# Gated graph network over 3125 nodes with dense adjacency matrix products

A Trainium2 kernel in raw Bass, and a series of changes to it. Each change is traced through the code, then its result is given.

The kernel builds a dense F16 adjacency in `adj` from one-hot products over 196 windows of 16 nodes, then runs graph convolutions and neighbour-mean layers as matmuls against it, with batch and layer norms between them. Edge gates are computed in 104 blocks of 512 edges, stored to `G_d`, and read back in a late phase together with the gathered source embeddings in `E1_d` and destination rows from `HV_d`. Each engine has its own instruction stream in one block: sync moves data, gpsimd makes keys and gathers, vector and scalar do elementwise work, and the tensor engine writes PSUM. Large buffers such as `big`, `H`, `S` and `wreg` are reused from phase to phase through overlapping views. Only named semaphores order the engines, with thresholds inside the loops written as functions of the loop index, and two parities double-buffer most streams.

## The inputs

The reference program's inputs, by name, type and shape:

~~~text
x: float32 [3125, 48]
src: int32 [53125]
dst: int32 [53125]
edge_attr_40: float32 [53125, 40]
edge_weight: float32 [53125]
node_type_119: int32 [3125]
node_vec: float32 [3125]
L0_gnn_timestep: float32 [1]
L0_gnn_Wtm: float32 [128, 128]
L0_gnn_btm: float32 [128]
L0_gnn_W_in: float32 [48, 144]
L0_gnn_b_in: float32 [144]
L0_gnn_g_in: float32 [144]
L0_gnn_be_in: float32 [144]
L0_gnn_Wt1: float32 [128, 432]
L0_gnn_bt1: float32 [432]
L0_gnn_Wc1: float32 [144, 432]
L0_gnn_bc1: float32 [432]
L0_gnn_g1: float32 [432]
L0_gnn_be1: float32 [432]
L0_gnn_Wt2: float32 [128, 144]
L0_gnn_bt2: float32 [144]
L0_gnn_Wc2: float32 [432, 144]
L0_gnn_bc2: float32 [144]
L0_gnn_g2: float32 [144]
L0_gnn_be2: float32 [144]
L0_gnn_W_out: float32 [144, 48]
L0_gnn_b_out: float32 [48]
L0_gnn_g_out: float32 [48]
L0_gnn_be_out: float32 [48]
L1_gnn_W_self1: float32 [48, 48]
L1_gnn_W_neigh1: float32 [48, 48]
L1_gnn_b1: float32 [48]
L1_gnn_W_self2: float32 [48, 48]
L1_gnn_W_neigh2: float32 [48, 48]
L1_gnn_b2: float32 [48]
L3_gnn_W1: float32 [48, 40]
L3_gnn_b1: float32 [48]
L3_gnn_W2: float32 [48, 48]
L3_gnn_b2: float32 [48]
L3_gnn_emb: float32 [119, 32]
L3_gnn_adaptW: float32 [32, 32]
L3_gnn_gamma: float32 [48]
L3_gnn_beta: float32 [48]
~~~

## The kernel

This version passes the check below. Parts that the changes do not touch are left out, as marked.

~~~python
from contextlib import ExitStack
import numpy as np
import concourse.bass as bass
from concourse import mybir
F32 = mybir.dt.float32
F16 = mybir.dt.float16
I32 = mybir.dt.int32
ALU = mybir.AluOpType
ACT = mybir.ActivationFunctionType
AX = mybir.AxisListType.X
N, E, C, RBF, NEL, GD = 3125, 53125, 48, 40, 119, 32
P = 128
NT = -(-N // P)
NP = NT * P
TAIL = N - (NT - 1) * P
C3, C9 = 3 * C, 9 * C
C2P = 2 * C
EPS = 1e-5
LOW = 4096.0
WIN = 16
NWIN = -(-N // WIN)
NC = NWIN * WIN
CODE = 64
WCH = 4
NCHUNK = 4 * (-(-E // 512))
EP = NCHUNK * P
NB = NCHUNK // 4
QT = [6, 6, 6, 7]
QCOL = [0, 768, 1536, 2304]
QW = [768, 768, 768, NC - 2304]
QMAX = max(QW)
SW = 7 * P
M2, M3 = 4, 2
R2, R3 = C9 // M2, C3 // M3
HALF = NC // 2
SC = 7
SCW = NC // SC
HROW = 80
def two_pi_parts():
    a = 6.28125
    b = float(np.float32(2 * np.pi - a))
    return a, b, float(2 * np.pi - a - b)
def build(nc, d, out):
    with ExitStack() as ctx:
        def sb(name, shape, dt):
            return ctx.enter_context(nc.sbuf_tensor(name, shape, dt))
        def sem(name):
            return ctx.enter_context(nc.semaphore(name))
        adj = sb("adj", [P, NT, NC], F16)
        big = sb("big", [P, 3600], F32)
        H = sb("H", [P, 7200], F16)
        S = sb("S", [P, 3, SW], F32)
        X = sb("X", [P, NT, C], F32)
# ... lines 54 to 63 left out
        comb = sb("comb", [P, C], F32)
        pidx = sb("pidx", [P, 1], F32)
        half = sb("half", [P, 1], F32)
        cols = sb("cols", [P, 31], F32)
# ... lines 68 to 70 left out
        e1ix = sb("e1ix", [P, 2, 2], I32)
        ps = ctx.enter_context(nc.psum_tensor("ps", [P, 8, 512], F32))
        G_d = nc.dram_tensor("gate_edges", [NB, P, 4 * C], F32, kind="Internal").ap()
        E1_d = nc.dram_tensor("emb_src_edges", [NB, P, 4 * GD], F32, kind="Internal").ap()
        TN1_d = nc.dram_tensor("emb_nodes", [NP, GD], F32, kind="Internal").ap()
        HV_d = nc.dram_tensor("hv_nodes", [NP, HROW], F32, kind="Internal").ap()
        DI_d = nc.dram_tensor("dinv_row", [NP], F32, kind="Internal").ap()
        R2_d = nc.dram_tensor("relu2", [R2, M2, NC], F32, kind="Internal").ap()
        R3_d = nc.dram_tensor("relu3", [R3, M3, NC], F32, kind="Internal").ap()
        ID_d = nc.dram_tensor("identity", [P, P], F16, kind="Internal").ap()
        bigC3 = big[:, :].rearrange("p (t f) -> p t f", f=C3)
        hA = big[:, 0:1200].rearrange("p (t f) -> p t f", f=C)
        hT = big[:, 1200:2400].rearrange("p (t f) -> p t f", f=C)
        hY = big[:, 2400:3600].rearrange("p (t f) -> p t f", f=C)
        H1 = H[:, 0:2400].rearrange("p (t g h f) -> p t g h f", g=1, h=2, f=C)
        H3 = H[:, :].rearrange("p (t g h f) -> p t g h f", g=3, h=2, f=C)
        Hf = H[:, :].bitcast(F32)
        HfC3 = Hf.rearrange("p (t f) -> p t f", f=C3)
        Hf1 = Hf[:, 0:1200].rearrange("p (t f) -> p t f", f=C)
# ... lines 90 to 103 left out
        tw = wreg[:, 1020:1040]
        ident16 = wreg[:, 1040:1104].bitcast(F16)
        iota16 = wreg[:, 1104:1168].bitcast(F16)
        dst_i = big[:, 0:NCHUNK].bitcast(I32)
        src_i = big[:, NCHUNK:2 * NCHUNK].bitcast(I32)
# ... lines 109 to 111 left out
        cw = big[:, 5 * NCHUNK:6 * NCHUNK]
        wtab = big[:, 2496:2496 + NWIN]
        key = big[:, 2692:2692 + 24].rearrange("p (b t k) -> p b t k", b=2, t=3)
        c0i = big[0:1, 2716:2716 + NWIN].bitcast(I32)
        c0f = big[0:1, 2912:2912 + NWIN]
        gst = big[:, 3108:3108 + 384].rearrange("p (b f) -> p b f", b=2)
        last_i = big[0:104, 3492:3496].bitcast(I32)
# ... lines 119 to 122 left out
        iota_w = H[:, 4224:4624]
        cmp_w = Hf[0:104, 2320:2320 + NWIN * 4].rearrange("p (g w) -> p g w", g=4)
        attr = Sflat[0:RBF, 0:1024].rearrange("p (b e) -> p b e", b=2)
        silu = Sflat[0:C + 1, 1024:2048].rearrange("p (b e) -> p b e", b=2)
# ... lines 127 to 142 left out
        lm = af[:, o1 + 1544:o1 + 1928].rearrange("p (b k f) -> p b k f", b=2, k=4)
        lmh = af[:, o1 + 1928:o1 + 2312].bitcast(F16).rearrange("p (b k h f) -> p b k h f", b=2, k=4, h=2)
        lix = af[:, o1 + 2320:o1 + 2328].bitcast(I32).rearrange("p (b k) -> p b k", b=2)
        aggS = af[:, o1 + 2400:o1 + 2400 + NP]
# ... lines 147 to 149 left out
        CB = {}
# ... lines 151 to 155 left out
        def col(nm, rows=P):
            a, w = CB[nm]
            return cols[0:rows, a:a + w]
        names = """in_small in_edges in_types in_x in_cw tables_tt tables_T t_onehot t_mm t_evac tn_stored
            consts ones_row c0_cmp c0_sum c0_ready keys_prep dve_step act_step pool_step
            t_emb t_mm1 t_rel t_mm2 bias_ready t_r
            key_ready onehots_built win_done win_evac
            attr_in0 attr_in1 z_done silu_done gate_done g_evac gstored0 gstored1 cw_ready
            pool_passed deg_h deg_mm deg_row deg_tr deg_col dinv_stored dinv_in
            var_ready std_ready h_scaled h_hi h_res h_ready spmm_done spmm_evac
            n1_done n1_evac nq_done nq_evac fe_done fe_evac r_stored bn_read
            bn_in bn_mm bn_cent bn_sq bn_aff
            w0_in w1_in w1_ready w2_in w3_in w4_in w5_in w6_in w7_in fold_t fold_mm fold_w ring0 ring1 ring2 ring3
            cv_done cv_evac tr_done tr_evac self_done self_evac
            ident_ready ident_kept flip_done flip_evac adj_i adj_noi adj_t e1_in0 e1_in1 e1_got0 e1_got1 e1_st0 e1_st1
            hv_ready hv_stored late_in lcw_ready l_in0 l_in1 l_got0 l_got1 l_msg l_hi l_res l_lo l_oh l_mm
            agg_evac agg_mm tot_in tot_mm out_ready out_done relu_in relu_out padz ln_x""".split()
        s = {n: sem(n) for n in names}
        class Chain:
            def __init__(self, eng, semaphore):
                self.eng, self.sem, self.n = eng, semaphore, 0
            def __call__(self, instruction):
                self.n += 1
                instruction.then_inc(self.sem, 1)
                self.eng.wait_ge(self.sem, self.n)
        block = ctx.enter_context(nc.Block())
        GCN_FEATURE = (1, 2)
        GROUPS = [1, 3, 3, 1, 1, 1, 1, 1]
        UNIT0 = [4 * sum(GROUPS[:i]) for i in range(9)]
        NODE_ORDER = {3: 0, 4: 1, 5: 2, 6: 3, 7: 4}
        FE0 = {1: 0, 2: 4 * 2 * M2}
        def quarter_used(eng, i, q):
            if i == 0:
                eng.wait_ge(s["n1_done"], sum(QT[:q + 1]))
            elif i in GCN_FEATURE:
                eng.wait_ge(s["fe_done"], FE0[i] + 2 * (M2 if i == 1 else M3) * (q + 1))
            else:
                eng.wait_ge(s["nq_done"], 4 * NODE_ORDER[i] + q + 1)
        def bc(ap, n):
            return ap.broadcast_to(n)
        @block.sync
        def _(sp):
            def pb(name, n=P):
                return d[name][None, :].broadcast_to([n, d[name].shape[0]])
# ... lines 200 to 202 left out
                     (col("btm"), d["btm"][:, None]), (col("freq"), d["freq"][:, None]),
                     (col("tstep"), d["timestep"][None, :].broadcast_to([P, 1])), (nvec[:, :], d["node_vec"])]
            for nm, r in (("bc1", R2), ("bt1", R2), ("g1", R2), ("be1", R2),
                          ("bc2", R3), ("bt2", R3), ("g2", R3), ("be2", R3)):
                small.append((col(nm, r), d[nm]))
            for o, i in small:
                sp.dma_start(o, i).then_inc(s["in_small"], 16)
            sp.dma_start(typ[0:NEL, :], d["node_type"][None, :].broadcast_to([NEL, NP])).then_inc(s["in_types"], 16)
            sp.dma_start(X[:, :, :], d["x"].rearrange("(t p) f -> p t f", p=P)).then_inc(s["in_x"], 16)
            sp.wait_ge(s["ident_ready"], 1)
            sp.dma_start(ID_d, ident16).then_inc(s["ident_kept"], 16)
            sp.wait_ge(s["t_evac"], 4)
            sp.dma_start(TN1_d.rearrange("(t p) f -> p t f", p=P), tn[:, :, 0:GD]).then_inc(s["tn_stored"], 16)
            sp.dma_start(HV_d[:, C:HROW].rearrange("(t p) f -> p t f", p=P), tn[:, :, GD:2 * GD]).then_inc(s["tn_stored"], 16)
            sp.dma_start(dst_i, d["dst"]).then_inc(s["in_edges"], 16)
            sp.dma_start(src_i, d["src"]).then_inc(s["in_edges"], 16)
            sp.dma_start(last_i, d["dst"][P - 1:P, :].rearrange("o (p g) -> (o p) g", g=4)).then_inc(s["in_edges"], 16)
            sp.dma_start(cw, d["edge_weight"]).then_inc(s["in_cw"], 16)
            sp.wait_ge(s["padz"], 1)
            def load_attr(b, par):
                sp.wait_ge(s["silu_done"], b + 1)
                sp.dma_start(attr[:, par, :], d["edge_attr"][:, bass.ds(b * 512, 512)]).then_inc(s[f"attr_in{par}"], 16)
            def store_gate(b, par):
                sp.wait_ge(s["g_evac"], b + 3)
                sp.dma_start(G_d[bass.ds(b, 1), :, :].rearrange("o p f -> (o p) f"), gst[:, par, :]).then_inc(s[f"gstored{par}"], 16)
            with sp.Fori(0, NB // 2) as i:
                load_attr(i * 2, 0)
                load_attr(i * 2 + 1, 1)
                store_gate(i * 2, 0)
                store_gate(i * 2 + 1, 1)
            sp.wait_ge(s["deg_tr"], 1)
            sp.wait_ge(s["gstored0"], 16 * (NB // 2))
            sp.wait_ge(s["gstored1"], 16 * (NB // 2))
            w = wreg
            for o, i in ((w[0:C, 0:C3], d["W_in"]), (w[C:C2P, 0:C3], d["W_in"]), (w[:, C3:2 * C3], pb("b_in")),
# ... lines 238 to 242 left out
            def dinv_quarter(i, q):
                k = 4 * (i - 1) + q
                if k:
                    sp.wait_ge(s["spmm_evac"], UNIT0[i] + 3 * q)
                sp.dma_start(dinv_q[:, 0:QW[q]], DI_d[None, QCOL[q]:QCOL[q] + QW[q]].broadcast_to([P, QW[q]])).then_inc(s["dinv_in"], 16)
            def store_relu(i, q, dram, rows, m):
                k0 = FE0[i] + 2 * m * (q + 1)
                sp.wait_ge(s["fe_evac"], k0)
                sp.dma_start(dram[:, :, QCOL[q]:QCOL[q] + QW[q]], rst[0:rows, 0:m, 0:QW[q]]).then_inc(s["r_stored"], 16)
# ... lines 252 to 281 left out
            ring_tiles(2, R3_d, R3, M3)
            sp.wait_ge(s["bn_aff"], 2)
            for k, nm in enumerate(("W_self1", "W_neigh1", "sb1", "W_self2", "W_neigh2", "sb2")):
                if nm[0] == "s":
                    sp.dma_start(w[:, C * k:C * k + C], pb(nm)).then_inc(s["w4_in"], 16)
                else:
                    sp.dma_start(w[0:C, C * k:C * k + C], d[nm]).then_inc(s["w4_in"], 16)
                    if "neigh" in nm:
                        sp.dma_start(w[C:C2P, C * k:C * k + C], d[nm]).then_inc(s["w4_in"], 16)
            sp.wait_ge(s["ident_kept"], 16)
            sp.dma_start(ident16, ID_d).then_inc(s["w4_in"], 16)
            sp.wait_ge(s["nq_evac"], 20)
            for k, nm in enumerate(("gamma", "beta")):
                sp.dma_start(w[:, 512 + C * k:512 + C * k + C], pb(nm)).then_inc(s["w6_in"], 16)
            sp.dma_start(ldst, d["dst"]).then_inc(s["late_in"], 16)
            sp.dma_start(lsrc_i, d["src"]).then_inc(s["late_in"], 16)
            sp.dma_start(lcw, d["edge_weight"]).then_inc(s["late_in"], 16)
            sp.wait_ge(s["hv_ready"], 1)
            sp.dma_start(HV_d[:, 0:C].rearrange("(t p) f -> p t f", p=P), hT).then_inc(s["hv_stored"], 16)
            sp.wait_ge(s["e1_st0"], 16 * NB)
            sp.wait_ge(s["e1_st1"], 16 * NB)
            def load_late(b, par):
                sp.wait_ge(s["l_msg"], b + 1)
                sp.dma_start(lg[:, par, :, :].rearrange("p k f -> p (k f)"), G_d[bass.ds(b, 1), :, :].rearrange("o p f -> (o p) f")).then_inc(s[f"l_in{par}"], 16)
                sp.dma_start(le[:, par, :, :].rearrange("p k f -> p (k f)"), E1_d[bass.ds(b, 1), :, :].rearrange("o p f -> (o p) f")).then_inc(s[f"l_in{par}"], 16)
            with sp.Fori(0, NB // 2) as i:
                load_late(i * 2, 0)
                load_late(i * 2 + 1, 1)
# ... lines 310 to 315 left out
        def _(pool):
            g = nc.gpsimd
            step = Chain(pool, s["pool_step"])
            g.iota(pidx[:, :], [[0, 1]], base=0, channel_multiplier=1, allow_small_or_imprecise_dtypes=True).then_inc(s["consts"], 1)
            g.iota(iota16, [[1, P]], base=0, channel_multiplier=0, allow_small_or_imprecise_dtypes=True).then_inc(s["consts"], 1)
            pool.wait_ge(s["t_evac"], 4)
            g.iota(iota_w, [[CODE, NT], [1, WIN]], base=0, channel_multiplier=0, allow_small_or_imprecise_dtypes=True).then_inc(s["consts"], 1)
            g.iota(wtab, [[WIN, NWIN]], base=0, channel_multiplier=0, allow_small_or_imprecise_dtypes=True).then_inc(s["consts"], 1)
            pool.wait_ge(s["consts"], 4)
            pool.wait_ge(s["keys_prep"], 1)
            pool.wait_ge(s["c0_ready"], 1)
            def window_keys(w, par):
                pool.wait_ge(s["onehots_built"], w + 1)
                c0 = pool.value_load(c0i[0:1, bass.ds(w, 1)], min_val=0, max_val=NCHUNK - WCH)
                g.tensor_tensor(key[:, par, 1, :], dst_f[:, bass.ds(c0, WCH)], bc(wtab[:, bass.ds(w, 1)], [P, WCH]),
                                ALU.subtract).then_inc(s["pool_step"], 1)
                g.tensor_copy(key[:, par, 2, :], lo_f[:, bass.ds(c0, WCH)])
                pool.wait_ge(s["pool_step"], w * 2 + 1)
                pool.sem_inc(s["pool_passed"], 1)
                g.tensor_scalar(key[:, par, 1, :], key[:, par, 1, :], float(WIN), -1.0, ALU.min, ALU.max).then_inc(s["pool_step"], 1)
                pool.wait_ge(s["pool_step"], w * 2 + 2)
                g.tensor_tensor(key[:, par, 0, :], key[:, par, 1, :], hi_f[:, bass.ds(c0, WCH)], ALU.add).then_inc(s["key_ready"], 1)
            with pool.Fori(0, NWIN // 2) as i:
                window_keys(i * 2, 0)
                window_keys(i * 2 + 1, 1)
            def gather_src(b, par):
                turn = (b - par) * 8
                pool.wait_ge(s[f"e1_st{par}"], turn)
                pool.dma_start(e1ix[:, par, :], d["src"][:, bass.ds(b * 2, 2)]).then_inc(s[f"e1_in{par}"], 16)
                pool.wait_ge(s[f"e1_in{par}"], turn + 16)
                pool.sem_inc(s["pool_passed"], 1)
                for k in range(2):
                    g.indirect_dma_start(out=e1st[:, par, k, :], out_offset=None, in_=TN1_d,
                                         in_offset=bass.IndirectOffsetOnAxis(ap=e1ix[:, par, k:k + 1], axis=0)).then_inc(s[f"e1_got{par}"], 16)
            pool.wait_ge(s["tn_stored"], 32)
            with pool.Fori(0, NB) as i:
                gather_src(i * 2, 0)
                gather_src(i * 2 + 1, 1)
                for par in range(2):
                    pool.wait_ge(s[f"e1_got{par}"], i * 32 + 32)
                    pool.dma_start(E1_d[bass.ds(i, 1), :, 2 * GD * par:2 * GD * par + 2 * GD].rearrange("o p f -> (o p) f"),
                                   e1st[:, par, :, :].rearrange("p k f -> p (k f)")).then_inc(s[f"e1_st{par}"], 16)
            pool.wait_ge(s["nq_evac"], 20)
            g.iota(iota_n, [[1, NC]], base=-(NC // 2), channel_multiplier=0, allow_small_or_imprecise_dtypes=True).then_inc(s["consts"], 1)
            pool.wait_ge(s["hv_stored"], 16)
            pool.wait_ge(s["late_in"], 48)
            def gather_dst(b, par):
                pool.wait_ge(s["l_msg"], b + 1)
                g.tensor_copy(lix[:, par, :], ldst[:, bass.ds(b * 4, 4)]).then_inc(s["pool_step"], 1)
                pool.wait_ge(s["pool_step"], b + (2 * NWIN + 1))
                pool.sem_inc(s["pool_passed"], 1)
                for k in range(4):
                    g.indirect_dma_start(out=lh[:, par, k, :], out_offset=None, in_=HV_d,
                                         in_offset=bass.IndirectOffsetOnAxis(ap=lix[:, par, k:k + 1], axis=0)).then_inc(s[f"l_got{par}"], 16)
            with pool.Fori(0, NB // 2) as i:
                gather_dst(i * 2, 0)
                gather_dst(i * 2 + 1, 1)
        @block.vector
        def _(dve):
            v = nc.vector
            step = Chain(dve, s["dve_step"])
            dve.sem_inc(s["onehots_built"], 2)
            dve.sem_inc(s["g_evac"], 2)
            step(v.memset(w1t[:, C:P], 0.0))
            dve.wait_ge(s["consts"], 2)
            step(v.tensor_scalar(half[:, :], pidx[:, :], float(C), 1.0 / LOW - 1.0, ALU.is_ge, ALU.mult))
            step(v.tensor_scalar(half[:, :], half[:, :], 1.0, None, ALU.add))
            step(v.tensor_scalar(sq[:, 0:C], iota16[:, 0:C], pidx[:, 0:1], None, ALU.is_equal))
            step(v.tensor_scalar(sq[:, C:C + 1], pidx[:, :], -float(C), None, ALU.add))
            step(v.tensor_scalar(comb[:, :], iota16[:, 0:C], sq[:, C:C + 1], None, ALU.is_equal))
            step(v.tensor_tensor(comb[:, :], comb[:, :], sq[:, 0:C], ALU.add))
            step(v.tensor_scalar(comb[:, :], comb[:, :], half[:, 0:1], None, ALU.mult))
            v.tensor_scalar(ident16, iota16, pidx[:, 0:1], None, ALU.is_equal).then_inc(s["ident_ready"], 1)
            dve.wait_ge(s["in_small"], 16 * 22)
            A, B, D = two_pi_parts()
            ang, kk, r, ph = tw[:, 0:1], tw[:, 1:2], tw[:, 2:3], tw[:, 3:4]
            step(v.tensor_tensor(ang, col("tstep"), col("freq"), ALU.mult))
            step(v.tensor_scalar(ph, pidx[:, :], 64.0, float(np.pi / 2), ALU.is_ge, ALU.mult))
            step(v.tensor_tensor(kk, ang, ph, ALU.add))
            step(v.tensor_scalar(kk, kk, float(1 / (2 * np.pi)), 12582912.0, ALU.mult, ALU.add))
            step(v.tensor_scalar(kk, kk, -12582912.0, None, ALU.add))
            step(v.scalar_tensor_tensor(r, kk, -A, ang, ALU.mult, ALU.add))
# ... lines 398 to 413 left out
            dve.wait_ge(s["in_types"], 16)
            v.tensor_scalar(onehot_t[0:NEL, :], typ[0:NEL, :], pidx[0:NEL, 0:1], None, ALU.is_equal).then_inc(s["t_onehot"], 1)
            for j in range(4):
                n = min(8, NT - 8 * j)
# ... lines 418 to 426 left out
            dve.wait_ge(s["c0_sum"], 1)
            step(v.tensor_scalar(c0f, ps[0:1, 3, 0:NWIN], float(NCHUNK - WCH), None, ALU.min))
            v.tensor_copy(c0i, c0f).then_inc(s["c0_ready"], 1)
            step(v.tensor_copy(dst_f, dst_i))
# ... lines 431 to 451 left out
            def window_onehots(w, par):
                dve.wait_ge(s["key_ready"], w + 1)
                dve.wait_ge(s["win_done"], w + 1)
                for k in range(WCH):
                    v.tensor_scalar(mov[:, par, k, :], iota_w, key[:, par, 0, k:k + 1], None, ALU.is_equal)
                    last = v.tensor_scalar(sta[:, par, k, :], iota16, key[:, par, 2, k:k + 1], None, ALU.is_equal)
                last.then_inc(s["onehots_built"], 1)
            def gate_out(b, par):
                dve.wait_ge(s["gate_done"], b + 3)
                dve.wait_ge(s[f"gstored{par}"], (b - par) * 8)
                v.tensor_tensor(gst[:, par, :].rearrange("p (k f) -> p k f", k=4), ps[:, 4 + par, 0:4 * C].rearrange("p (k f) -> p k f", k=4),
                                bc(cw[:, bass.ds(b * 4, 4)].unsqueeze(2), [P, 4, C]), ALU.mult).then_inc(s["g_evac"], 1)
            with dve.Fori(0, NWIN // 4) as i:
                window_onehots(i * 4, 0)
                window_onehots(i * 4 + 1, 1)
                gate_out(i * 2, 0)
                window_onehots(i * 4 + 2, 0)
                window_onehots(i * 4 + 3, 1)
                gate_out(i * 2 + 1, 1)
            with dve.Fori(NWIN // 4, NB // 2) as i:
                gate_out(i * 2, 0)
                gate_out(i * 2 + 1, 1)
            dve.wait_ge(s["win_evac"], NWIN + 2)
            def diagonal(op):
                last = NC - P * (NT - 1)
                for t in range(NT):
                    wd = min(P, NC - P * t)
                    i = v.tensor_tensor(adj[0:wd, t, P * t:P * t + wd], adj[0:wd, t, P * t:P * t + wd], ident16[0:wd, 0:wd], op)
                return i
            diagonal(ALU.add).then_inc(s["adj_i"], 1)
            v.memset(ones16, 1.0).then_inc(s["deg_h"], 1)
            dve.wait_ge(s["gstored0"], 16 * (NB // 2))
            dve.wait_ge(s["gstored1"], 16 * (NB // 2))
            dve.wait_ge(s["deg_mm"], 1)
            dve.wait_ge(s["key_ready"], NWIN)
            for c in range(SC):
                i = v.tensor_copy(degrow[:, c * SCW:(c + 1) * SCW], ps[0:1, c, 0:SCW])
# ... lines 489 to 496 left out
            def sqrt_of(a, n, rows=P):
                nsq[0] += 1
                v.tensor_copy(sq[0:rows, 0:n], a).then_inc(s["var_ready"], 1)
                dve.wait_ge(s["std_ready"], nsq[0])
# ... lines 501 to 504 left out
            def layernorm(out_h, tmp, gamma=None, beta=None, src=None):
                src = X[:, :, :] if src is None else src
                step(v.tensor_reduce(stat[:, 0, :], src, AX, ALU.add))
                step(v.tensor_scalar(stat[:, 0, :], stat[:, 0, :], 1.0 / C, None, ALU.mult))
                step(v.tensor_tensor(out_h, src, bc(stat[:, 0, :].unsqueeze(2), [P, NT, C]), ALU.subtract))
                step(v.tensor_tensor(tmp, out_h, out_h, ALU.mult))
                step(v.tensor_reduce(stat[:, 1, :], tmp, AX, ALU.add))
                step(v.tensor_scalar(stat[:, 1, :], stat[:, 1, :], 1.0 / C, EPS, ALU.mult, ALU.add))
                sqrt_of(stat[:, 1, :], NT)
                step(v.reciprocal(stat[:, 1, :], sq[:, 0:NT]))
                step(v.tensor_tensor(out_h, out_h, bc(stat[:, 1, :].unsqueeze(2), [P, NT, C]), ALU.mult))
                if gamma is None:
                    step(v.tensor_scalar(out_h, out_h, 0.0, None, ALU.max))
            nsplit = [0]
            def split(val, hview, scale=None):
                k = nsplit[0] = nsplit[0] + 1
                shape = list(val.shape)
                if scale is None:
                    dve.sem_inc(s["h_scaled"], 1)
                else:
                    v.tensor_tensor(val, val, bc(scale[:, :].unsqueeze(2), shape), ALU.mult).then_inc(s["h_scaled"], 1)
                    dve.wait_ge(s["h_scaled"], k)
                dve.wait_ge(s["h_hi"], k)
                if hview.shape[2] == 1:
                    v.tensor_tensor(val, val, hview[:, :, 0, 0, :], ALU.subtract).then_inc(s["h_res"], 1)
                else:
                    for gi in range(3):
                        i = v.tensor_tensor(val[:, :, C * gi:C * gi + C], val[:, :, C * gi:C * gi + C], hview[:, :, gi, 0, :], ALU.subtract)
                    i.then_inc(s["h_res"], 1)
            def rows_of(region, k, w):
                return region[:, k * w:(k + 1) * w]
            def bn_nodes(k, val, F, gB, bB):
                dve.wait_ge(s["bn_mm"], 2 * k + 1)
                step(v.tensor_scalar(sq[:, 0:F], ps[:, 4, 0:F], 1.0 / N, None, ALU.mult))
                v.tensor_tensor(val, val, bc(sq[:, 0:F].unsqueeze(1), [P, NT, F]), ALU.subtract).then_inc(s["bn_cent"], 1)
                dve.wait_ge(s["bn_cent"], k + 1)
                dve.wait_ge(s["bn_mm"], 2 * k + 2)
                step(v.tensor_scalar(sq[:, 0:F], ps[:, 5, 0:F], 1.0 / N, EPS, ALU.mult, ALU.add))
                nsq[0] += 1
                dve.sem_inc(s["var_ready"], 1)
                dve.wait_ge(s["std_ready"], nsq[0])
                step(v.reciprocal(sq[:, 0:F], sq[:, 0:F]))
                step(v.tensor_tensor(sq[:, 0:F], sq[:, 0:F], gB, ALU.mult))
                step(v.tensor_tensor(val, val, bc(sq[:, 0:F].unsqueeze(1), [P, NT, F]), ALU.mult))
                step(v.tensor_tensor(val, val, bc(bB.unsqueeze(1), [P, NT, F]), ALU.add))
                step(v.tensor_scalar(val, val, 0.0, None, ALU.max))
                dve.sem_inc(s["bn_aff"], 1)
# ... lines 552 to 631 left out
            def node_quarters(i, fn):
                for q in range(4):
                    k = 4 * NODE_ORDER[i] + q
                    dve.wait_ge(s["nq_done"], k + 1)
                    n, t0 = QT[q], 6 * q
                    fn(ps[:, 4 + q % 2, 0:n * C].rearrange("p (t f) -> p t f", f=C), t0, n)
                    dve.sem_inc(s["nq_evac"], 1)
            def out_conv(p_, t0, n):
                step(v.tensor_tensor(hY[:, t0:t0 + n, :], p_, bc(dinv[:, t0:t0 + n].unsqueeze(2), [P, n, C]), ALU.mult))
                step(v.tensor_tensor(hY[:, t0:t0 + n, :], hY[:, t0:t0 + n, :], bc(wreg[:, C3:C3 + C].unsqueeze(1), [P, n, C]), ALU.add))
            node_quarters(3, out_conv)
            bn_nodes(1, hY, C, wreg[:, C3 + C:C3 + 2 * C], wreg[:, C3 + 2 * C:C3 + 3 * C])
            step(v.tensor_tensor(X[:, :, :], X[:, :, :], hY, ALU.add))
            dve.wait_ge(s["w4_in"], 144)
            step(diagonal(ALU.subtract))
            dve.sem_inc(s["adj_noi"], 1)
            step(v.tensor_scalar(wreg[0:C2P, C:2 * C], wreg[0:C2P, C:2 * C], half[0:C2P, 0:1], None, ALU.mult))
            step(v.tensor_scalar(wreg[0:C2P, 4 * C:5 * C], wreg[0:C2P, 4 * C:5 * C], half[0:C2P, 0:1], None, ALU.mult))
            step(v.tensor_copy(wreg[:, 288:416], ident16))
            dve.sem_inc(s["w1_ready"], 1)
            def self_term(layer, bB):
                for j in range(7):
                    k = 7 * layer + j
                    n = min(4, NT - 4 * j)
                    dve.wait_ge(s["tr_done"], k + 1)
                    v.tensor_copy(Sflat[0:C, (k % 2) * 512:(k % 2) * 512 + n * P], ps[0:C, 4 + k % 2, 0:n * P]).then_inc(s["tr_evac"], 1)
                    dve.wait_ge(s["self_done"], k + 1)
                    v.tensor_tensor(hY[:, 4 * j:4 * j + n, :], ps[:, 6 + k % 2, 0:n * C].rearrange("p (t f) -> p t f", f=C),
                                    bc(bB.unsqueeze(1), [P, n, C]), ALU.add).then_inc(s["self_evac"], 1)
                dve.wait_ge(s["self_evac"], 7 * layer + 7)
            def sage(dst, relu):
                def fn(p_, t0, n):
                    a = hT[:, t0:t0 + n, :]
                    step(v.tensor_tensor(a, p_, bc(rdeg[:, t0:t0 + n].unsqueeze(2), [P, n, C]), ALU.mult))
                    step(v.tensor_tensor(a, a, hY[:, t0:t0 + n, :], ALU.add))
                    if relu:
                        step(v.tensor_scalar(dst[:, t0:t0 + n, :], a, 0.0, None, ALU.max))
                    else:
                        step(v.tensor_tensor(dst[:, t0:t0 + n, :], dst[:, t0:t0 + n, :], a, ALU.add))
                return fn
            layernorm(hA, hT)
            dve.sem_inc(s["ln_x"], 1)
            self_term(0, wreg[:, 2 * C:3 * C])
            split(hA, H1)
            step(v.memset(Sflat[:, :], 0.0))
            dve.sem_inc(s["padz"], 1)
            node_quarters(4, sage(hA, True))
            dve.sem_inc(s["ln_x"], 1)
            self_term(1, wreg[:, 5 * C:6 * C])
            split(hA, H1)
            step(v.memset(Sflat[:, :], 0.0))
            dve.sem_inc(s["padz"], 1)
            node_quarters(5, sage(X, False))
            FL = [(a, b) for a in range(NT) for b in range(a + 1)]
            layernorm(hA, hT)
            dve.wait_ge(s["flip_evac"], len(FL))
            v.tensor_copy(H[:, 0:P], bc(ones16[:, 0:1], [P, P])) if False else None
            step(v.memset(H[:, 0:4], 1.0))
            nv = H[:, 8:8 + 4 * NT].rearrange("p (t k) -> p t k", k=4)
            step(v.memset(H[:, 8:8 + 4 * NT], 1.0))
            step(v.tensor_copy(nv[:, :, 1], nvec[:, :]))
            step(v.tensor_tensor(stat[:, 0, :], nvec[:, :], nv[:, :, 1], ALU.subtract))
            step(v.tensor_scalar(nv[:, :, 2], stat[:, 0, :], LOW, None, ALU.mult))
            dve.sem_inc(s["tot_in"], 1)
            dve.wait_ge(s["tot_mm"], 1)
            tr3 = big[0:4, 1200:1200 + NC] if False else Sflat[0:4, 0:SC * 384]
# ... lines 698 to 703 left out
            step(v.memset(rtot[:, :], 1.0))
            for r, a in ((P, slice(0, NT - 1)), (64, slice(NT - 1, NT))):
                step(v.tensor_scalar(stat[0:r, 1, a], totp[0:r, a, 0], 1.0, None, ALU.add))
                step(v.tensor_copy(stat[0:r, 0, a], totp[0:r, a, 1]))
                step(v.scalar_tensor_tensor(rtot[0:r, a], totp[0:r, a, 2], 1.0 / LOW, stat[0:r, 0, a], ALU.mult, ALU.add))
            step(v.tensor_scalar(rtot[:, :], rtot[:, :], 1e-8, None, ALU.max))
            step(v.reciprocal(rtot[:, :], rtot[:, :]))
            sqrt_of(stat[:, 1, :], NT)
            step(v.reciprocal(dinv[:, :], sq[:, 0:NT]))
            diagonal(ALU.add).then_inc(s["adj_t"], 1)
            step(v.memset(Sflat[:, :], 0.0))
            dve.sem_inc(s["padz"], 1)
            split(hA, H1, dinv)
            def light(dst, add):
                def fn(p_, t0, n):
                    a = hT[:, t0:t0 + n, :]
                    step(v.tensor_tensor(a, p_, bc(dinv[:, t0:t0 + n].unsqueeze(2), [P, n, C]), ALU.mult))
                    if add:
                        step(v.tensor_tensor(dst[:, t0:t0 + n, :], dst[:, t0:t0 + n, :], a, ALU.add))
                    else:
                        step(v.tensor_copy(dst[:, t0:t0 + n, :], a))
# ... lines 725 to 734 left out
            dve.wait_ge(s["consts"], 5)
            dve.sem_inc(s["l_msg"], 2)
            dve.sem_inc(s["l_res"], 2)
            base = step.n
            def message(b, par, first):
# ... lines 740 to 744 left out
                for k in range(2):
                    v.tensor_scalar(ohn[:, par, k, :], iota_n, lsrc[:, bass.ds(b * 4 + k, 1)], None, ALU.is_equal)
                dve.wait_ge(s["dve_step"], n0 + 1)
                v.tensor_reduce(la[:, par, :], ldot[:, par, :, :], AX, ALU.add).then_inc(s["dve_step"], 1)
# ... lines 749 to 754 left out
                for k in range(2, 4):
                    ins = v.tensor_scalar(ohn[:, par, k, :], iota_n, lsrc[:, bass.ds(b * 4 + k, 1)], None, ALU.is_equal)
                dve.wait_ge(s["l_hi"], b + 1)
                v.tensor_tensor(lm[:, par, :, :], lm[:, par, :, :], lmh[:, par, :, 0, :], ALU.subtract).then_inc(s["l_res"], 1)
            with dve.Fori(0, NB // 2) as i:
                message(i * 2, 0, False)
                message(i * 2 + 1, 1, False)
            step.n = base + 4 * NB
            dve.wait_ge(s["agg_mm"], 4)
            step(v.tensor_copy(hT, Hf1)) if False else None
# ... lines 765 to 779 left out
        def _(act):
# ... lines 781 to 788 left out
            def evac_window(w, par):
                act.wait_ge(s["win_done"], w + 3)
                a.activation(adj[:, :, bass.ds(w * WIN, WIN)], ps[:, par, 0:NT * WIN].rearrange("p (s x) -> p s x", x=WIN),
                             ACT.Copy).then_inc(s["win_evac"], 1)
            def gate_silu(b, par):
                act.wait_ge(s["z_done"], b + 1)
                act.wait_ge(s["gate_done"], b + 1)
                a.activation(silu[0:C, par, :], ps[0:C, 2 + par, :], ACT.Silu, bias=b1c).then_inc(s["silu_done"], 1)
# ... lines 797 to 807 left out
            def sqrt_served(n, rows=P):
                nsq[0] += 1
                act.wait_ge(s["var_ready"], nsq[0])
                a.activation(sq[0:rows, 0:n], sq[0:rows, 0:n], ACT.Sqrt).then_inc(s["std_ready"], 1)
            nsplit = [0]
            def split(val, hview):
                k = nsplit[0] = nsplit[0] + 1
                act.wait_ge(s["h_scaled"], k)
                gs = hview.shape[2]
                for gi in range(gs):
                    ins = a.activation(hview[:, :, gi, 0, :], val[:, :, C * gi:C * gi + C], ACT.Copy)
                ins.then_inc(s["h_hi"], 1)
                act.wait_ge(s["h_res"], k)
                for gi in range(gs):
                    ins = a.activation(hview[:, :, gi, 1, :], val[:, :, C * gi:C * gi + C], ACT.Copy, scale=LOW)
                ins.then_inc(s["h_ready"], 1)
# ... lines 824 to 832 left out
            def bn_square(k, val, out_sq):
                act.wait_ge(s["bn_cent"], k + 1)
                a.activation(out_sq, val, ACT.Square).then_inc(s["bn_sq"], 1)
                sqrt_served(val.shape[2])
# ... lines 837 to 873 left out
            FL = [(x, y) for x in range(NT) for y in range(x + 1)]
            for k, (x, y) in enumerate(FL):
                act.wait_ge(s["flip_done"], k + 1)
                bank = 4 + k % 4
                wx, wy = min(P, NC - P * x), min(P, NC - P * y)
                pb_ = ps[:, bank, 0:P].bitcast(F16)
                if x != y:
                    a.activation(adj[0:wx, x, P * y:P * y + wy], pb_[0:wx, 0:wy], ACT.Copy)
                a.activation(adj[0:wy, y, P * x:P * x + wx], pb_[0:wy, P:P + wx], ACT.Copy).then_inc(s["flip_evac"], 1)
            sqrt_served(NT)
            split(hA, H1)
# ... lines 885 to 891 left out
            def parts(b, par):
                act.wait_ge(s["l_msg"], b + 3)
                act.wait_ge(s["l_mm"], b + 1)
                a.activation(lmh[:, par, :, 0, :], lm[:, par, :, :], ACT.Copy).then_inc(s["l_hi"], 1)
                act.wait_ge(s["l_res"], b + 3)
                a.activation(lmh[:, par, :, 1, :], lm[:, par, :, :], ACT.Copy, scale=LOW).then_inc(s["l_lo"], 1)
            with act.Fori(0, NB // 2) as i:
                parts(i * 2, 0)
                parts(i * 2 + 1, 1)
            act.wait_ge(s["l_mm"], NB + 2)
            for c in range(SC):
                ins = a.activation(aggS[0:C2P, c * SCW:(c + 1) * SCW], ps[0:C2P, c, 0:SCW], ACT.Copy)
# ... lines 904 to 906 left out
        def _(pe):
# ... lines 908 to 941 left out
            def gate_hidden(b, par):
                pe.wait_ge(s[f"attr_in{par}"], (b - par) * 8 + 16)
                pe.wait_ge(s["silu_done"], b + 1)
                mm(ps[:, 2 + par, :], w1t, attr[:, par, :], start=True, stop=True).then_inc(s["z_done"], 1)
# ... lines 946 to 960 left out
            with pe.Fori(NWIN // 4, NB // 2) as i:
# ... lines 962 to 964 left out
                gate_product(i * 2 + 1, 1)
            pe.wait_ge(s["g_evac"], NB + 2)
            pe.wait_ge(s["adj_i"], 1)
            pe.wait_ge(s["deg_h"], 1)
            for t in range(NT):
# ... lines 970 to 1062 left out
            def node_tiles(i, q, wv):
                k = 4 * NODE_ORDER[i] + q
                pe.wait_ge(s["spmm_evac"], UNIT0[i] + q + 1)
                if k >= 2:
                    pe.wait_ge(s["nq_evac"], k - 1)
                for j in range(QT[q]):
                    ins = mm(ps[:, 4 + q % 2, C * j:C * j + C], S[0:C2P, q % 2, P * j:P * j + P], wv, start=True, stop=True)
                ins.then_inc(s["nq_done"], 1)
            def node_conv(i, wv):
                for q in range(4):
                    spmm(i, q, 0, H1)
                    if q:
                        node_tiles(i, q - 1, wv)
                node_tiles(i, 3, wv)
            node_conv(3, comb[0:C2P, :])
            bn_sums(1, hY, Hf1, C, s["nq_evac"], 4)
            def self_product(layer, wv):
                pe.wait_ge(s["ln_x"], layer + 1)
                if layer == 0:
                    pe.wait_ge(s["w1_ready"], 5)
                idf = wreg[:, 288:416]
                for j in range(7):
                    k = 7 * layer + j
                    n = min(4, NT - 4 * j)
                    if k >= 2:
                        pe.wait_ge(s["self_evac"], k - 1)
                    for t in range(n):
                        ins = nc.tensor.transpose(ps[0:C, 4 + k % 2, P * t:P * t + P], hA[:, 4 * j + t, :], idf)
                    ins.then_inc(s["tr_done"], 1)
                    pe.wait_ge(s["tr_evac"], k + 1)
                    for t in range(n):
                        ins = mm(ps[:, 6 + k % 2, C * t:C * t + C], Sflat[0:C, (k % 2) * 512 + t * P:(k % 2) * 512 + t * P + P], wv, start=True, stop=True)
                    ins.then_inc(s["self_done"], 1)
            pe.wait_ge(s["adj_noi"], 1)
            self_product(0, wreg[0:C, 0:C])
            node_conv(4, wreg[0:C2P, C:2 * C])
            self_product(1, wreg[0:C, 3 * C:4 * C])
            node_conv(5, wreg[0:C2P, 4 * C:5 * C])
            pe.wait_ge(s["nq_evac"], 12)
            id16 = ident16
            FL = [(x, y) for x in range(NT) for y in range(x + 1)]
            for k, (x, y) in enumerate(FL):
                if k >= 4:
                    pe.wait_ge(s["flip_evac"], k - 3)
                bank = 4 + k % 4
                wx, wy = min(P, NC - P * x), min(P, NC - P * y)
                pb_ = ps[:, bank, 0:P].bitcast(F16)
                if x != y:
                    nc.tensor.transpose(pb_[0:wx, 0:P], adj[:, y, P * x:P * x + wx], id16)
                nc.tensor.transpose(pb_[0:wy, P:2 * P], adj[:, x, P * y:P * y + wy], id16).then_inc(s["flip_done"], 1)
            pe.wait_ge(s["tot_in"], 1)
            nv = H[:, 8:8 + 4 * NT].rearrange("p (t k) -> p t k", k=4)
# ... lines 1115 to 1124 left out
            ins.then_inc(s["tot_mm"], 1)
            pe.wait_ge(s["adj_t"], 1)
            node_conv(6, comb[0:C2P, :])
            node_conv(7, comb[0:C2P, :])
            def scatter(b, par, first, last):
# ... lines 1130 to 1135 left out
                ins.then_inc(s["l_mm"], 1)
            pe.wait_ge(s["nq_evac"], 20)
            scatter(0, 0, True, False)
            scatter(1, 1, False, False)
            with pe.Fori(1, NB // 2 - 1) as i:
                scatter(i * 2, 0, False, False)
                scatter(i * 2 + 1, 1, False, False)
            scatter(NB - 2, 0, False, False)
            scatter(NB - 1, 1, False, True)
            pe.wait_ge(s["agg_evac"], 1)
            for t in range(NT):
                ins = mm(ps[:, t // 10, C * (t % 10):C * (t % 10) + C], aggS[0:C2P, P * t:P * t + P], comb[0:C2P, :], start=True, stop=True)
            ins.then_inc(s["agg_mm"], 4)
def kernel(**x):
    import concourse.bacc as _bacc
    from concourse.bass_utils import run_bass_kernel_spmd as _run
    def arr(name):
        return np.asarray(x[name])
    def by_chunk(a, fill):
        full = np.full(EP, fill, a.dtype)
        full[:E] = a
        return np.ascontiguousarray(full.reshape(NCHUNK, P).T)
    def by_tile(a):
        full = np.zeros(NP, a.dtype)
        full[:N] = a
        return np.ascontiguousarray(full.reshape(NT, P).T)
    def by_block(a, m):
        return np.ascontiguousarray(a.reshape(m, -1).T)
# ... lines 1164 to 1192 left out
    for name, a in ins.items():
        a = np.ascontiguousarray(a)
        arrays["in_" + name] = a
        aps[name] = nc.dram_tensor("in_" + name, a.shape, mybir.dt.from_np(a.dtype), kind="ExternalInput").ap()
    out = nc.dram_tensor("out_0", [N, C], F32, kind="ExternalOutput").ap()
# ... lines 1198 to 1201 left out
~~~

## The check

Each version is built for the chip and then run in the instruction-level simulator with its race detector on. The run must end, and the outputs must be finite and agree with the reference within bounds. A version can fail by a data race (a PSUM bank conflict among them), a semaphore race, a deadlock, NaN or inf, wrong values, a read of memory that it has not written, or a refusal by the build. The simulator fills memory that was never written with NaN and refuses most reads of bytes that still belong to an earlier tile.

## Change 1, to the kernel above

~~~diff
--- before.py
+++ after.py
@@ -348,7 +348,7 @@
                     g.indirect_dma_start(out=e1st[:, par, k, :], out_offset=None, in_=TN1_d,
                                          in_offset=bass.IndirectOffsetOnAxis(ap=e1ix[:, par, k:k + 1], axis=0)).then_inc(s[f"e1_got{par}"], 16)
             pool.wait_ge(s["tn_stored"], 32)
-            with pool.Fori(0, NB) as i:
+            def gather_pair(i):
                 gather_src(i * 2, 0)
                 gather_src(i * 2 + 1, 1)
                 for par in range(2):
~~~

The change replaces the header `with pool.Fori(0, NB) as i:` in the gpsimd block with `def gather_pair(i):`, which takes the former loop body as its own. Two things are to be checked: whether `E1_d` is written for every block before `load_late` reads it, and whether `e1_st0` and `e1_st1` reach the `16 * NB` that the sync block waits for.

`E1_d` is filled by `pool.dma_start(E1_d[bass.ds(i, 1), :, 2 * GD * par:2 * GD * par + 2 * GD]`, which stands in the body that now belongs to `gather_pair`. A Python `def` binds a name and emits instructions only when it is called. The name is local to the gpsimd function, and the remainder of that function is printed whole: the wait on `nq_evac`, the `iota_n` fill, the waits on `hv_stored` and `late_in`, `gather_dst` and its loop. None of them calls `gather_pair`, so no gather from `TN1_d` and no store to `E1_d` is issued, and no block is written.

`E` = 53125 gives `NB` = 104, so sync waits for 16 * 104 = 1664 on each parity. Those counts belong to 104 stores of 16 each per parity, and zero stores leave `e1_st0` at 0. `sp.wait_ge(s["e1_st0"], 16 * NB)` precedes the `load_late` loop on the sync stream, so `l_in0` and `l_in1` get none of its increments. Gpsimd has already moved past the place of the stores, so the sync wait is never met and the kernel deadlocks.

Verdict: it deadlocks.

Result: the version deadlocked.

~~~text
DeadlockException: Deadlock detected!
simulate(): machine quiescent with 5 timeline(s) still parked — deadlock:
  The program has branches, so an instruction said to be still to come may never run.
  Core 0: SP is stuck at I-293 (EventSemaphore, just after kernel.py:300): e1_st0 (Sem201) is 0 and must be >= 1664. Nothing found on this core adds to it.
  Core 0: DVE is stuck at I-8360 (FusedRegOps, just before kernel.py:744): l_in0 (Sem207) is 0 and must be >= 32. SP I-308 (DMACopy, kernel.py:305) would add 16, but comes 5 instructions after I-293, where SP is stuck; 1 more instruction would add to it.
[cut]
~~~

## Change 2, to the kernel above

~~~diff
--- before.py
+++ after.py
@@ -348,13 +348,16 @@
                     g.indirect_dma_start(out=e1st[:, par, k, :], out_offset=None, in_=TN1_d,
                                          in_offset=bass.IndirectOffsetOnAxis(ap=e1ix[:, par, k:k + 1], axis=0)).then_inc(s[f"e1_got{par}"], 16)
             pool.wait_ge(s["tn_stored"], 32)
-            with pool.Fori(0, NB) as i:
+            def gather_pair(i):
                 gather_src(i * 2, 0)
                 gather_src(i * 2 + 1, 1)
                 for par in range(2):
                     pool.wait_ge(s[f"e1_got{par}"], i * 32 + 32)
                     pool.dma_start(E1_d[bass.ds(i, 1), :, 2 * GD * par:2 * GD * par + 2 * GD].rearrange("o p f -> (o p) f"),
                                    e1st[:, par, :, :].rearrange("p k f -> p (k f)")).then_inc(s[f"e1_st{par}"], 16)
+            gather_pair(0)
+            with pool.Fori(1, NB) as i:
+                gather_pair(i)
             pool.wait_ge(s["nq_evac"], 20)
             g.iota(iota_n, [[1, NC]], base=-(NC // 2), channel_multiplier=0, allow_small_or_imprecise_dtypes=True).then_inc(s["consts"], 1)
             pool.wait_ge(s["hv_stored"], 16)
@@ -458,16 +461,20 @@
                 last.then_inc(s["onehots_built"], 1)
             def gate_out(b, par):
                 dve.wait_ge(s["gate_done"], b + 3)
-                dve.wait_ge(s[f"gstored{par}"], (b - par) * 8)
+                if not isinstance(b, int):
+                    dve.wait_ge(s[f"gstored{par}"], (b - par) * 8)
                 v.tensor_tensor(gst[:, par, :].rearrange("p (k f) -> p k f", k=4), ps[:, 4 + par, 0:4 * C].rearrange("p (k f) -> p k f", k=4),
                                 bc(cw[:, bass.ds(b * 4, 4)].unsqueeze(2), [P, 4, C]), ALU.mult).then_inc(s["g_evac"], 1)
-            with dve.Fori(0, NWIN // 4) as i:
+            def windows_and_gates(i):
                 window_onehots(i * 4, 0)
                 window_onehots(i * 4 + 1, 1)
                 gate_out(i * 2, 0)
                 window_onehots(i * 4 + 2, 0)
                 window_onehots(i * 4 + 3, 1)
                 gate_out(i * 2 + 1, 1)
+            windows_and_gates(0)
+            with dve.Fori(1, NWIN // 4) as i:
+                windows_and_gates(i)
             with dve.Fori(NWIN // 4, NB // 2) as i:
                 gate_out(i * 2, 0)
                 gate_out(i * 2 + 1, 1)
~~~

The change peels the first iteration off the `gather_pair` loop and the window-and-gate loop, and makes the `gstored` wait in `gate_out` conditional on `b` not being an int. Two things are to be checked: whether no earlier store can be reading `gst` when `gate_out` runs with an int `b`, and whether peeled calls and shortened loops cover each index once with matching semaphore thresholds.

An int `b` reaches `gate_out` only through `windows_and_gates(0)`, as `gate_out(0, 0)` and `gate_out(1, 1)`; inside `Fori`, `b` derives from the loop variable. The threshold `(b - par) * 8` is 0 in both calls, so the omitted wait held nothing back. `store_gate(0, 0)` waits for `g_evac` 3 and `store_gate(1, 1)` for 4; `dve.sem_inc(s["g_evac"], 2)` supplies two, and the two calls supply the rest. Each half of `gst` is therefore written before its first store reads it. At `i` = 1 the looped calls wait for 16 on `gstored0` and `gstored1`, which protects the reuse.

On gpsimd, `gather_pair(0)` plus `Fori(1, NB)` makes 1 + 103 = 104 pairs, so each `e1_st` semaphore reaches 1664 = `16 * NB`. The peeled pair waits for 0 on `e1_st`, 16 on `e1_in` and 32 on `e1_got`, matching one index load and two gathers per parity. Pair 1 waits for 16 on `e1_st`, the first store. On vector, `NWIN // 4` is 49: windows 0 to 3 are peeled and 4 to 195 looped, while gates run 0, 1, then 2 to 97, then 98 to 103. Every index occurs once with its original thresholds, apart from the two omitted waits for 0.

Verdict: it passes the check.

Result: the version passed the check.

## Change 3, to the kernel above

~~~diff
--- before.py
+++ after.py
@@ -288,8 +288,6 @@
                     sp.dma_start(w[0:C, C * k:C * k + C], d[nm]).then_inc(s["w4_in"], 16)
                     if "neigh" in nm:
                         sp.dma_start(w[C:C2P, C * k:C * k + C], d[nm]).then_inc(s["w4_in"], 16)
-            sp.wait_ge(s["ident_kept"], 16)
-            sp.dma_start(ident16, ID_d).then_inc(s["w4_in"], 16)
             sp.wait_ge(s["nq_evac"], 20)
             for k, nm in enumerate(("gamma", "beta")):
                 sp.dma_start(w[:, 512 + C * k:512 + C * k + C], pb(nm)).then_inc(s["w6_in"], 16)
~~~

The change removes the sync block's wait on `ident_kept` and the DMA that reloads `ident16` from `ID_d`, with its increment of `w4_in`. Two things are to be checked: whether `ident16` holds the identity when `diagonal(ALU.subtract)` and the later transposes read it, and whether the remaining DMAs bring `w4_in` to the 144 that the vector block waits for.

`ident16` is `wreg[:, 1040:1104]` viewed as F16, built at the start of the vector block and saved to `ID_d`. The sync loop just before the removed lines writes `w` columns 0 to 288, six slots of `C` = 48, so it does not touch columns 1040 to 1104; the earlier loads into `w` are not all printed. `step(diagonal(ALU.subtract))` stands on the vector stream directly after `dve.wait_ge(s["w4_in"], 144)`. Whatever `ident16` holds then matters only if that wait passes, so the count decides first.

The loop over six names issues one DMA each for `W_self1`, `sb1`, `W_self2` and `sb2`, and two each for `W_neigh1` and `W_neigh2`. That is 8 DMAs of 16, or 128; the removed reload was the ninth, making 144. The vector engine stops at 128.

Sync has gone on to `sp.wait_ge(s["nq_evac"], 20)`. `node_quarters(3, out_conv)` has added 4; the calls for 4 and 5 come behind the vector engine's wait. The tensor engine needs `adj_noi`, whose `dve.sem_inc` is also behind it. Vector lacks 16 on `w4_in`, sync waits on vector, and the kernel deadlocks.

Verdict: it deadlocks.

Result: the version deadlocked.

~~~text
DeadlockException: Deadlock detected!
simulate(): machine quiescent with 21 timeline(s) still parked — deadlock:
  core 0 I-1385: parked on SemWait { wait: SyncWait { sync_type: semaphore, id: 173, ant_name: Some("w4_in"), wait_mode: sem_ge_imm, wait_value: Some(144), wait_reg: None }, receive_overhead_ns: 7 }
  core 0 I-1386: parked on DeviceAcquire { device: Engine { engine: DVE, component: WAIT_STAGE }, role: OTHER, parts: DeviceParts { mask: 65535, mode: 0 } }
  core 0 I-1387: parked on DeviceAcquire { device: Engine { engine: DVE, component: WAIT_STAGE }, role: OTHER, parts: DeviceParts { mask: 65535, mode: 0 } }
  core 0 I-1388: parked on DeviceAcquire { device: Engine { engine: DVE, component: WAIT_STAGE }, role: OTHER, parts: DeviceParts { mask: 65535, mode: 0 } }
[cut]
~~~
